# A change to a kernel

A Trainium2 kernel in raw Bass. Each change is traced through the code before it is run; then its result is given, and at the end why.

## The inputs

From the reference program:

~~~python
kernel_name = 'mk_adaln_d1_jaxref_r8_b87bcb'
_drawn_inputs = setup_inputs
def setup_inputs(seed: int=0):
    np.random.seed(seed)
    _w = jnp.asarray
    def _L0_attn_setup():
        import jax, jax.numpy as jnp
        import numpy as np
        NHEAD = 8
        ATTN_EPS = 1e-06
        LN_EPS = 1e-05
        def _layernorm(y, g, b):
            mu = jnp.mean(y, axis=-1, keepdims=True)
            var = jnp.var(y, axis=-1, keepdims=True)
            return (y - mu) * jax.lax.rsqrt(var + LN_EPS) * g + b
        key = jax.random.key(seed)
        ks = jax.random.split(key, 6)
        B, L, D = (2, 1024, 128)
        s = 1.0 / np.sqrt(D)
        return {'x': jax.random.normal(ks[0], (B, L, D), jnp.float32), 'Wq': jax.random.normal(ks[1], (D, D), jnp.float32) * s, 'Wm': jax.random.normal(ks[2], (D, D), jnp.float32) * s, 'W1': jax.random.normal(ks[3], (D, 2 * D), jnp.float32) * s, 'W2': jax.random.normal(ks[4], (2 * D, D), jnp.float32) * (1.0 / np.sqrt(2 * D)), 'g1': jnp.ones((D,), jnp.float32), 'b1': jnp.zeros((D,), jnp.float32), 'g2': jnp.ones((D,), jnp.float32), 'b2': jnp.zeros((D,), jnp.float32)}
    _L0_attn_in = _L0_attn_setup()
    def _L0_ffn_setup():
        import jax, jax.numpy as jnp
        import numpy as np
        key = jax.random.key(seed)
        k0, k1, k2, k3 = jax.random.split(key, 4)
        B, S, D, F, E = (8, 256, 128, 256, 8)
        x = jax.random.normal(k0, (B, S, D), dtype=jnp.float32)
        Wg = jax.random.normal(k1, (D, E), dtype=jnp.float32) * 0.02
        W1 = jax.random.normal(k2, (E, D, F), dtype=jnp.float32) * 0.02
        W2 = jax.random.normal(k3, (E, F, D), dtype=jnp.float32) * 0.02
        return {'x': x, 'Wg': Wg, 'W1': W1, 'W2': W2}
    _L0_ffn_in = _L0_ffn_setup()
    _L0_c = _w((lambda *s: np.random.randn(*s).astype(np.float32) * 0.05)(2, 128))
    _L0_wmod = _w((lambda *s: np.random.randn(*s).astype(np.float32) * 0.05)(128, 6 * 128) * 128 ** (-0.5))
    _d = {'L0_attn_x': _L0_attn_in['x'], 'L0_attn_Wq': _L0_attn_in['Wq'], 'L0_attn_Wm': _L0_attn_in['Wm'], 'L0_attn_W1': _L0_attn_in['W1'], 'L0_attn_W2': _L0_attn_in['W2'], 'L0_attn_g1': _L0_attn_in['g1'], 'L0_attn_b1': _L0_attn_in['b1'], 'L0_attn_g2': _L0_attn_in['g2'], 'L0_attn_b2': _L0_attn_in['b2'], 'L0_ffn_Wg': _L0_ffn_in['Wg'], 'L0_ffn_W1': _L0_ffn_in['W1'], 'L0_ffn_W2': _L0_ffn_in['W2'], 'L0_c': _L0_c, 'L0_wmod': _L0_wmod}
    _x0 = _d['L0_attn_x']
    _d['L0_attn_x'] = jax.random.normal(jax.random.fold_in(jax.random.key(seed), 1), (2, 2048, 128), dtype=_x0.dtype)
    del _x0
    return _d
def setup_inputs(seed=0):
    import zlib
    import numpy as np
    out = dict(_drawn_inputs(seed))
    spreads = {'L0_attn_g1': (1.0, 0.2),
     'L0_attn_b1': (0.0, 0.334),
     'L0_attn_g2': (1.0, 0.2),
     'L0_attn_b2': (0.0, 0.332)}
    factors = {'L0_ffn_Wg': 8.0, 'L0_ffn_W1': 8.0, 'L0_ffn_W2': 8.0}
    for name, (base, spread) in spreads.items():
        noise = np.random.default_rng([zlib.crc32(name.encode()), seed]).standard_normal(out[name].shape)
        drawn = base * np.exp(spread * noise) if base else spread * noise
        out[name] = jnp.asarray(drawn.astype(out[name].dtype))
    for name, factor in factors.items():
        out[name] = (out[name] * factor).astype(out[name].dtype)
    return out
~~~

## The kernel

This version passes the check below. Parts that the changes do not touch are left out, as marked.

~~~python
from contextlib import ExitStack
import concourse.bass as bass
from concourse import mybir
F32 = mybir.dt.float32
BF16 = mybir.dt.bfloat16
I32 = mybir.dt.int32
ALU = mybir.AluOpType
ACT = mybir.ActivationFunctionType
AX = mybir.AxisListType
P = 128
B, L, D = 2, 2048, 128
H, HD = 8, 16
E, F = 8, 256
CAP = B * L // E
TB = L // P
NT = B * TB
GT = 4
G = NT // GT
GB = G // B
W = GT * P
LN_EPS = 1e-5
ATTN_EPS = 1e-6
BITS = 3
HALF = 15
ROUNDS = HALF // BITS
NC = 2 ** BITS
DV = 5
MT = NT + E - 1
EARLY = 3
NJ = MT
R = 8
RW = 4
POOLQ = 3
NL = NJ // R * R
def build(nc, x, Wq, Wm, W1, W2, g1, b1, g2, b2, Wg, EW1, EW2, c, wmod, table, out):
    with ExitStack() as ctx:
        def sb(name, shape, dt=F32):
            return ctx.enter_context(nc.sbuf_tensor(name, shape, dt))
        def psum(name):
            return ctx.enter_context(nc.psum_tensor(name, [P, 512], F32))
        def sem(name):
            return ctx.enter_context(nc.semaphore(name))
# ... lines 43 to 55 left out
        before = sb("before", [P, P], BF16); onesb = sb("onesb", [P, P], BF16)
# ... lines 57 to 94 left out
        def take(name, width):
            at = used[name]
            used[name] = at + width
            return spaces[name][:, at:at + width]
        def bf16(words, width, *dims):
            v = words.bitcast(BF16)
            return v.rearrange("p (t c) -> p t c", c=width) if not dims else v.rearrange("p (t v c) -> p t v c", v=dims[0], c=width)
# ... lines 102 to 113 left out
        pT, pF, pQ0, pQ1, pH0, pH1, pG, pL = (psum(n) for n in ("pT", "pF", "pQ0", "pQ1", "pH0", "pH1", "pG", "pL"))
        pQ, pH, pGL = (pQ0, pQ1), (pH0, pH1), (pG, pL)
        names = """ld_mod ld_attn ld_moe consts
            silu_exp silu_done mod_cols cols_ready mod_rows rows_read wmT_ready wmT_done wmw1_ready wmx_done qb_ready prep_done rows_done
            stats1 rs1 xn1 tx hT_done q_ready neg_done exp_done feat_done tf ft_done gt_done acc_done
            ks_done gts_done kv_ready kvt_done mall_ready mall_done
            den_ready z_done qp_done tq qT_done y1_ready m1_ready relu0 relu1 y2_ready sq1 sq2 u1_done u2_done yr_done x1_done
            stats3 rs3 xn3 tx3 h2_done lg_ready
# ... lines 122 to 125 left out
        S = {n: sem(n) for n in names}
# ... lines 127 to 130 left out
        def bgroup(t, g):
            return t[:, g * GT:(g + 1) * GT, :]
        def row4(r):
            return r.unsqueeze(1).to_broadcast([P, GT, D])
# ... lines 135 to 157 left out
            def link(ins):
                nonlocal n
                n += 1
                ins.then_inc(S["pool"], 1)
                gp.wait_ge(S["pool"], n)
# ... lines 163 to 197 left out
            def rsqrt(dst, src, tmp, scale, eps, width):
                link(gp.tensor_scalar(tmp, src, scale, eps, ALU.mult, ALU.add))
                return gp.tensor_tensor(dst, tmp, neghalf[:, 0:width], ALU.pow)
            def rs_a(g):
                gp.wait_ge(S["stats1"], g + 1)
                rsqrt(rs[:, g, :], mv[:, g, :, 1], ve[:, g, :], 1.0, LN_EPS, GT).then_inc(S["rs1"], 1)
            def acc(g):
                b = g // GB
                gp.wait_ge(S["xn1"], g + 1)
                if g:
                    gp.wait_ge(S["acc_done"], g)
                link(gp.tensor_tensor(t1[:, :, :], xn[:, g], row4(rA[:, b, :]), ALU.mult))
                link(gp.tensor_tensor(t1[:, :, :], t1[:, :, :], row4(rD[:, b, :]), ALU.add))
                gp.tensor_tensor(bgroup(x_sb, g), bgroup(x_sb, g), t1[:, :, :], ALU.add).then_inc(S["acc_done"], 1)
# ... lines 212 to 216 left out
            def qprime(g):
                gp.wait_ge(S["z_done"], g + 1)
                if g >= 2:
                    gp.wait_ge(S["tq"], g - 1)
                gp.wait_ge(S["ft_done"], g + 1)
                gp.tensor_tensor(qp[:, g % 2, :].rearrange("p (t c) -> p t c", c=HD),
                                 bgroup(feat, g).rearrange("p t (h c) -> p (t h) c", c=HD),
                                 z[:, g % 2, :].unsqueeze(2).to_broadcast([P, GT * H, HD]), ALU.mult).then_inc(S["qp_done"], 1)
            def yrs(g):
                gp.wait_ge(S["sq1"], g + 1)
                gp.wait_ge(S["sq2"], g + 1)
                if g >= 2:
                    gp.wait_ge(S["x1_done"], g - 1)
                rsqrt(yr[:, g % 2, :], ssq[:, g % 2, :], yv[:, g % 2, :], 1.0 / D, LN_EPS, 2 * GT).then_inc(S["yr_done"], 1)
            def rs3(g):
                gp.wait_ge(S["stats3"], g + 1)
                rsqrt(rs[:, g, :], mv[:, g, :, 1], ve[:, g, :], 1.0, LN_EPS, GT).then_inc(S["rs3"], 1)
            def h2tok(g):
                gp.wait_ge(S["xn3"], g + 1)
                if g:
                    gp.wait_ge(S["h2t_done"], g)
                link(gp.tensor_tensor(t2[:, :, :], xn[:, g], row4(cbR[:, g // GB, :]), ALU.mult))
                gp.tensor_tensor(bgroup(h2, g), t2[:, :, :], row4(modr[:, g // GB, 3 * D:4 * D]), ALU.add).then_inc(S["h2t_done"], 1)
            for s in range(G + 6):
                if s < G:
                    qprime(s)
                if 0 <= s - 4 < G:
                    rs3(s - 4)
                if 0 <= s - 3 < G:
                    yrs(s - 3)
                if EARLY <= s - 2 < G:
                    acc(s - 2)
            for g in range(G):
                h2tok(g)
            gp.wait_ge(S["slot_ready"], 1)
            nq = NT // 4
            for q in range(POOLQ, 4):
                for t in range(q * nq, (q + 1) * nq):
                    last = gp.tensor_scalar(ohlo[:, t, :], iota[:, :], lo[:, t:t + 1], None, ALU.is_equal)
                last.then_inc(S["lo_ready"], 1)
            gp.wait_ge(S["slots_done"], 1)
            gp.wait_ge(S["tab_done"], 16 * 2 * G)
            def gather(j):
                gp.indirect_dma_start(row[:, j % R, :], None, table[:, :], bass.IndirectOffsetOnAxis(gidx[:, j:j + 1], 0),
                                      bounds_check=B * L - 1, oob_is_err=False).then_inc(gathered[j % R], 16)
            def scatter(j):
                gp.indirect_dma_start(out.rearrange("b l d -> (b l) d"), bass.IndirectOffsetOnAxis(sidx[:, j:j + 1], 0),
                                      o_sb[:, j % R, :], None, bounds_check=B * L - 1, oob_is_err=False).then_inc(scattered[j % R], 16)
            for k in range(R):
                gather(k)
            for j in range(NJ):
                gp.wait_ge(S["o_done"], j + 1)
                scatter(j)
                if j + R < NJ:
                    gather(j + R)
        @block.scalar
        def _(act):
            n = 0
            act.dma_start(cT[:, :], c.rearrange("b d -> d b"), allow_slow_non_contiguous=True).then_inc(S["ld_mod"], 16)
            for dst, src in ((wq[:, :], Wq), (wm[:, :], Wm), (w1[:, :], W1), (w2[:, :, :], W2.rearrange("(k p) d -> p k d", p=P)),
                             (wg[:, :], Wg)):
                act.dma_start(dst, src).then_inc(S["ld_attn"], 16)
            for n, r in enumerate((g1, b1, g2, b2)):
                act.dma_start(rows[:, n, :], r.partition_broadcast(P)).then_inc(S["ld_attn"], 16)
            act.wait_ge(S["ld_mod"], 32)
            act.activation(ec[:, :], cT[:, :], ACT.Exp, scale=-1.0).then_inc(S["silu_exp"], 1)
            act.wait_ge(S["cols_ready"], 1)
            def a_hT(g):
                b = g // GB
                act.wait_ge(S["tx"], g + 1)
                if g >= 2:
                    act.wait_ge(S["q_ready"], g - 1)
                act.activation(hT[:, g % 2, :], pT[:, :], ACT.Identity, bias=colm[:, 0, b:b + 1],
                               scale=colm[:, 1, b:b + 1]).then_inc(S["hT_done"], 1)
            def a_exp(g):
                act.wait_ge(S["q_ready"], g + 1)
                if g >= 2:
                    act.wait_ge(S["feat_done"], g - 1)
                act.activation(ex[:, g % 2, :], pQ[g % 2][:, :], ACT.Relu, scale=-1.0).then_inc(S["neg_done"], 1)
                act.wait_ge(S["neg_done"], g + 1)
                act.activation(ex[:, g % 2, :], ex[:, g % 2, :], ACT.Exp, scale=-1.0).then_inc(S["exp_done"], 1)
            def a_ft(g):
                act.wait_ge(S["tf"], g + 1)
                act.copy(bgroup(feat, g), pF[:, :].rearrange("p (t d) -> p t d", d=D)).then_inc(S["ft_done"], 1)
            def a_kv(b):
                act.wait_ge(S["gt_done"], GB * (b + 1))
                act.copy(gts[:, b, :], pGL[b][:, 0:P]).then_inc(S["gts_done"], 1)
                act.wait_ge(S["mall_ready"], b + 1)
                act.copy(mall[:, b, :], pH1[:, 0:D + F]).then_inc(S["mall_done"], 1)
            for s in range(G + 3):
                if s < G:
                    a_hT(s)
                if s == 0:
                    act.wait_ge(S["mod_rows"], 1)
                    lv = pL[:, :].rearrange("p (b n) -> p b n", b=B)
                    for b in range(B):
                        act.copy(modr[:, b, 0:4 * D], pH[b][:, :])
                    act.activation(cbR[:, :, :], lv[:, :, 0:D], ACT.Identity, bias=ones[:, 0:1])
                    act.copy(modr[:, :, 4 * D:5 * D], lv[:, :, D:2 * D]).then_inc(S["rows_read"], 1)
                if 0 <= s - 1 < G:
                    a_exp(s - 1)
                if 0 <= s - 2 < G:
                    a_ft(s - 2)
                if s == GB + 3:
                    a_kv(0)
            a_kv(1)
            def a_qT(g):
                act.wait_ge(S["tq"], g + 1)
                if g >= 2:
                    act.wait_ge(S["m1_ready"], g - 1)
                act.copy(qT[:, g % 2, :], pF[:, :]).then_inc(S["qT_done"], 1)
            def a_relu(g):
                act.wait_ge(S["m1_ready"], g + 1)
                if g >= 2:
                    act.wait_ge(S["y2_ready"], g - 1)
                act.activation(hid[:, g % 2, 0, :], pH0[:, :], ACT.Relu).then_inc(S["relu0"], 1)
            def a_square(g, k, ready, done):
                act.wait_ge(S[ready], g + 1)
                if g >= 2:
                    act.wait_ge(S["yr_done"], g - 1)
                for t in range(GT):
                    last = act.activation(sqj[:, g % 2, k * GT + t, :], pQ[k][:, t * D:(t + 1) * D], ACT.Square,
                                          accum_out=ssq[:, g % 2, k * GT + t:k * GT + t + 1])
                last.then_inc(S[done], 1)
            def a_h2(g):
                b = g // GB
                act.wait_ge(S["tx3"], g + 1)
                if g >= 2:
                    act.wait_ge(S["lg_ready"], g - 1)
                act.activation(h2T[:, g % 2, :], pT[:, :], ACT.Identity, bias=colm[:, 2, b:b + 1],
                               scale=colm[:, 3, b:b + 1]).then_inc(S["h2_done"], 1)
            for s in range(G + 7):
                if 0 <= s - 6 < G:
                    a_h2(s - 6)
                if 0 <= s - 1 < G:
                    a_qT(s - 1)
                if 0 <= s - 2 < G:
                    a_square(s - 2, 0, "y1_ready", "sq1")
                    a_relu(s - 2)
                if 0 <= s - 3 < G:
                    a_square(s - 3, 1, "y2_ready", "sq2")
            act.wait_ge(S["lmax"], 1)
            act.activation(pe_[:, :, :, :].rearrange("p b e t -> p (b e t)"), m1[:, :, :, :].rearrange("p b e t -> p (b e t)"),
                           ACT.Exp).then_inc(S["exp2"], 1)
            for n in range(2 * ROUNDS):
                act.wait_ge(S["ncur_ready"], n + 1)
                keys = khi if n < ROUNDS else klo
                for j in range(DV, NC):
                    last = act.activation(junk[:, j, :], keys[:, :], ACT.Sign, bias=ncur[:, j - DV:j - DV + 1],
                                          accum_out=cnt[:, j:j + 1])
                last.then_inc(S["acounts"], 1)
            def a_xt(j, k):
                act.wait_ge(S["xt_ready"], j + 1)
                act.copy(xt[:, k % 2, :], (pT, pF)[k % 2][:, 0:P]).then_inc(S["xt_done"], 1)
            def a_w(j, k):
                e = act.value_load(eid[0:1, j], min_val=0, max_val=E - 1)
                act.copy(wcur[:, k:k + 1, 0:F], ew[:, bass.ds(e, 1), 0:F]).then_inc(S["w_done"], 1)
            def a_gelu(j, k):
                act.wait_ge(S["up_ready"], j + 1)
                act.activation(eh[:, k % 2, :], pH[k % 2][:, 0:F], ACT.Gelu).then_inc(S["eh_done"], 1)
            act.wait_ge(S["slots_done"], 1)
            act.wait_ge(S["ld_moe"], 48)
            a_w(slice(0, 1), 0)
            a_xt(0, 0)
            a_w(slice(1, 2), 1)
            with act.Fori(0, NL, R) as i:
                for k in range(R):
                    a_gelu(i + k, k)
                    a_xt(i + (k + 1), k + 1)
                    a_w(bass.ds(i + (k + 2), 1), (k + 2) % RW)
            for j in range(NL, NJ):
                a_gelu(j, j)
                if j + 1 < NJ:
                    a_xt(j + 1, j + 1)
                if j + 2 < NJ:
                    a_w(slice(j + 2, j + 3), (j + 2) % RW)
        @block.tensor
        def _(te):
            te.wait_ge(S["consts"], 1)
            te.wait_ge(S["silu_done"], 1)
            te.wait_ge(S["ld_mod"], 32)
            for n, j in enumerate((0, 1, 3, 4)):
                mm = te.matmul(pG[:, 2 * n:2 * n + 2], wmod_sb[:, j * D:(j + 1) * D], siluT[:, :], start=True, stop=True)
            mm.then_inc(S["mod_cols"], 1)
            te.wait_ge(S["silu_done"], 2)
            def p_tx(g):
                te.wait_ge(S["xn1"], g + 1)
                if g >= 1:
                    te.wait_ge(S["hT_done"], g)
                for t in range(GT):
                    mm = te.transpose(pT[:, t * P:(t + 1) * P], xn[:, g, t, :], ident[:, :])
                mm.then_inc(S["tx"], 1)
            def p_q(g):
                te.wait_ge(S["hT_done"], g + 1)
                if g >= 2:
                    te.wait_ge(S["feat_done"], g - 1)
                te.matmul(pQ[g % 2][:, :], wq[:, :], hT[:, g % 2, :], start=True, stop=True).then_inc(S["q_ready"], 1)
            def p_tf(g):
                te.wait_ge(S["feat_done"], g + 1)
                if g >= 1:
                    te.wait_ge(S["ft_done"], g)
                for t in range(GT):
                    mm = te.transpose(pF[:, t * P:(t + 1) * P], featT[:, (g * GT + t) * P:(g * GT + t + 1) * P], ident[:, :])
                mm.then_inc(S["tf"], 1)
            def p_gt(g):
                b = g // GB
                te.wait_ge(S["ft_done"], g + 1)
                for t in range(GT):
                    mm = te.matmul(pGL[b][:, 0:P], xn[:, g, t, :], feat[:, g * GT + t, :],
                                   start=(g % GB == 0 and t == 0), stop=(g % GB == GB - 1 and t == GT - 1))
                mm.then_inc(S["gt_done"], 1)
            def p_kv(b):
                te.wait_ge(S["gts_done"], b + 1)
                te.wait_ge(S["ks_done"], b + 1)
                te.wait_ge(S["rows_read"], 1)
                te.matmul(pH0[:, 0:P], wqm[:, b, :], gts[:, b, :], start=True, stop=False)
                te.matmul(pH0[:, 0:P], qbias[:, b, :], kdiag[:, b, :], start=False, stop=True).then_inc(S["kv_ready"], 1)
                te.wait_ge(S["kvt_done"], b + 1)
                if b:
                    te.wait_ge(S["mall_done"], b)
                te.matmul(pH1[:, 0:D + F], kvt[:, b, :], wmx[:, :], start=True, stop=True).then_inc(S["mall_ready"], 1)
            for s in range(G + 3):
                if s < G:
                    p_tx(s)
                if s == 0:
                    for b in range(B):
                        te.matmul(pH[b][:, 0:512], siluB[:, b, :], wmod_sb[:, 0:512], start=True, stop=True)
                    for b in range(B):
                        mm = te.matmul(pL[:, b * 256:(b + 1) * 256], siluB[:, b, :], wmod_sb[:, 512:768], start=True, stop=True)
                    mm.then_inc(S["mod_rows"], 1)
                    te.wait_ge(S["ld_attn"], 16 * 9)
                    te.transpose(pF[:, 0:P], wm[:, :], ident[:, :]).then_inc(S["wmT_ready"], 1)
                    te.wait_ge(S["cols_ready"], 1)
                    for b in range(B):
                        mm = te.matmul(pG[:, b * P:(b + 1) * P], saB[:, b, :], wq[:, :], start=True, stop=True)
                    mm.then_inc(S["qb_ready"], 1)
                if 0 <= s - 1 < G:
                    p_q(s - 1)
                if s == 1:
                    te.wait_ge(S["wmT_done"], 1)
                    te.matmul(pF[:, 0:F], wmT[:, :], w1[:, :], start=True, stop=True).then_inc(S["wmw1_ready"], 1)
                if s == 2:
                    te.wait_ge(S["wmx_done"], 1)
                if 0 <= s - 2 < G:
                    p_tf(s - 2)
                if s == 3:
                    te.wait_ge(S["prep_done"], 1)
                if 0 <= s - 3 < G:
                    if s - 3 == GB:
                        te.wait_ge(S["rows_read"], 1)
                    p_gt(s - 3)
                if s == GB + 3:
                    p_kv(0)
            p_kv(1)
            def p_den(g):
                b = g // GB
                if g >= 1:
                    te.wait_ge(S["z_done"], g)
                for t in range(GT):
                    mm = te.matmul(pG[:, t * H:(t + 1) * H], featT[:, (g * GT + t) * P:(g * GT + t + 1) * P],
                                   ksel[:, b, :], start=True, stop=True)
                mm.then_inc(S["den_ready"], 1)
            def p_tq(g):
                te.wait_ge(S["qp_done"], g + 1)
                if g >= 1:
                    te.wait_ge(S["qT_done"], g)
                for t in range(GT):
                    mm = te.transpose(pF[:, t * P:(t + 1) * P], qp[:, g % 2, t * P:(t + 1) * P], ident[:, :])
                mm.then_inc(S["tq"], 1)
            def p_y1(g):
                b = g // GB
                te.wait_ge(S["qT_done"], g + 1)
                if g % GB == 0:
                    te.wait_ge(S["mall_done"], b + 1)
                if g >= 1:
                    te.wait_ge(S["u1_done"], g)
                for t in range(GT):
                    mm = te.matmul(pQ0[:, t * D:(t + 1) * D], qT[:, g % 2, t * P:(t + 1) * P], mall[:, b, 0:D],
                                   start=True, stop=True)
                mm.then_inc(S["y1_ready"], 1)
                if g >= 1:
                    te.wait_ge(S["relu0"], g)
                    te.wait_ge(S["relu1"], g)
                for f in range(2):
                    mm = te.matmul(pH[f][:, :], mall[:, b, D + f * P:D + (f + 1) * P], qT[:, g % 2, :], start=True, stop=True)
                mm.then_inc(S["m1_ready"], 1)
            def p_y2(g):
                te.wait_ge(S["relu0"], g + 1)
                te.wait_ge(S["relu1"], g + 1)
                if g >= 1:
                    te.wait_ge(S["u2_done"], g)
                for t in range(GT):
                    for f in range(2):
                        mm = te.matmul(pQ1[:, t * D:(t + 1) * D], hid[:, g % 2, f, t * P:(t + 1) * P], w2[:, f, :],
                                       start=(f == 0), stop=(f == 1))
                mm.then_inc(S["y2_ready"], 1)
            def p_tx3(g):
                te.wait_ge(S["xn3"], g + 1)
                if g >= 1:
                    te.wait_ge(S["h2_done"], g)
                for t in range(GT):
                    mm = te.transpose(pT[:, t * P:(t + 1) * P], xn[:, g, t, :], ident[:, :])
                mm.then_inc(S["tx3"], 1)
            def p_lg(g):
                te.wait_ge(S["h2_done"], g + 1)
                for t in range(GT):
                    k = g * GT + t
                    mm = te.matmul(pL[:, k * E:(k + 1) * E], h2T[:, g % 2, t * P:(t + 1) * P], wg[:, :], start=True, stop=True)
                mm.then_inc(S["lg_ready"], 1)
            for s in range(G + 8):
                if s < G:
                    p_den(s)
                if 0 <= s - 1 < G:
                    p_tq(s - 1)
                if 0 <= s - 6 < G:
                    p_tx3(s - 6)
                if 0 <= s - 2 < G:
                    p_y1(s - 2)
                if 0 <= s - 3 < G:
                    p_y2(s - 3)
                if 0 <= s - 7 < G:
                    p_lg(s - 7)
            te.wait_ge(S["probs"], 1)
            for b in range(B):
                mm = te.transpose(pT[:, b * P:(b + 1) * P], pr[:, b, :, :].rearrange("p e t -> p (e t)"), ident[:, :])
            mm.then_inc(S["prt_ready"], 1)
            for n in range(2 * ROUNDS):
                if n:
                    te.wait_ge(S["digits"], 2 * n)
                te.matmul(pG[:, DV - 1:NC - 1], ones[:, :], c16[:, :], start=True, stop=False, skip_group_check=True)
                te.wait_ge(S["acounts"], n + 1)
                te.matmul(pG[:, DV - 1:NC - 1], half16[:, :], cnt[:, DV:NC], start=False, stop=True, skip_group_check=True)
                te.wait_ge(S["counts"], n + 1)
                te.matmul(pG[:, 0:DV - 1], same16[:, :], cnt[:, 1:DV], start=True, stop=True,
                          skip_group_check=True).then_inc(S["totals"], 1)
            te.wait_ge(S["diagT"], 1)
            te.matmul(pG[:, 0:P], ones[:, :], thd[:, :], start=True, stop=True).then_inc(S["thr_ready"], 1)
            te.wait_ge(S["gt_ready"], 1)
            te.matmul(pF[:, 0:B * P], onesb[:, :], gt_b[:, :, :, :].rearrange("p b e t -> p (b e t)"),
                      start=True, stop=True).then_inc(S["cgt_ready"], 1)
            te.wait_ge(S["rsum_ready"], 1)
            te.matmul(pL[:, 0:B * E], before[:, :], rsum[:, :, :].rearrange("p b e -> p (b e)"), start=True, stop=False,
                      skip_group_check=True)
            te.matmul(pL[:, E:2 * E], onesb[:, :], rsum[:, 0, :], start=False, stop=True,
                      skip_group_check=True).then_inc(S["base_ready"], 1)
            te.wait_ge(S["rank_ready"], 1)
            te.matmul(pL[:, 0:B * E], before[:, :], rsum[:, :, :].rearrange("p b e -> p (b e)"), start=True, stop=False,
                      skip_group_check=True)
            te.matmul(pL[:, E:2 * E], onesb[:, :], rsum[:, 0, :], start=False, stop=True, skip_group_check=True)
            for b in range(B):
                mm = te.matmul(pL[:, 2 * E:3 * E], onesb[:, :], rsum[:, b, :], start=(b == 0), stop=(b == B - 1),
                               skip_group_check=True)
            mm.then_inc(S["rbase_ready"], 1)
            for t in range(NT):
                q = t // (NT // 4)
                te.wait_ge(S["hi_ready"], q + 1)
                if q >= POOLQ:
                    te.wait_ge(S["lo_ready"], q - POOLQ + 1)
                mm = te.matmul(pG[:, 0:2 * NJ], ohlo[:, t, :], ohi[:, t, :, :].rearrange("p v j -> p (v j)"),
                               start=(t == 0), stop=(t == NT - 1))
            mm.then_inc(S["inv_ready"], 1)
            te.wait_ge(S["ohw_ready"], 1)
            for t in range(NT):
                mm = te.matmul(pL[:, 0:3 * NJ], ohlo[:, t, :], ohw[:, t, :, :].rearrange("p v j -> p (v j)"),
                               start=(t == 0), stop=(t == NT - 1))
            mm.then_inc(S["inv_ready"], 1)
            def p_xt(j, n, k):
                te.wait_ge(gathered[k % R], n)
                te.transpose((pT, pF)[k % 2][:, 0:P], row[:, k % R, 0:D], ident[:, :]).then_inc(S["xt_ready"], 1)
            def p_up(j, k):
                te.wait_ge(S["w_done"], j + 1)
                te.wait_ge(S["xt_done"], j + 1)
                for f in range(2):
                    mm = te.matmul(pH[k % 2][:, f * P:(f + 1) * P], wcur[:, k % RW, f * P:(f + 1) * P], xt[:, k % 2, :],
                                   start=True, stop=True)
                mm.then_inc(S["up_ready"], 1)
            def p_down(j, js, k):
                e = te.value_load(eid[0:1, js], min_val=0, max_val=E - 1)
                te.wait_ge(S["eh_done"], j + 1)
                te.wait_ge(S["y_free"], j + 1)
                for f in range(2):
                    mm = te.matmul(pQ[k % 2][:, 0:D], eh[:, k % 2, f * P:(f + 1) * P], ew[:, bass.ds(e, 1), F + f * D:F + (f + 1) * D],
                                   start=(f == 0), stop=(f == 1))
                mm.then_inc(S["y_ready"], 1)
            te.wait_ge(S["ld_moe"], 48)
            p_xt(0, 16, 0)
            with te.Fori(0, NL // R) as i:
                for k in range(R):
                    p_up(i * R + k, k)
                    p_xt(i * R + (k + 1), i * 16 + (16 if k < R - 1 else 32), k + 1)
# ... lines 607 to 613 left out
        def _(ve_):
            dve = ve_
            n = 0
            def link(ins):
                nonlocal n
                n += 1
                ins.then_inc(S["dve"], 1)
                dve.wait_ge(S["dve"], n)
            def stats(g, ready):
                for t in range(GT):
                    last = dve.bn_stats(bn[:, g, t, :], x_sb[:, g * GT + t, :])
                link(last)
                for t in range(GT):
                    last = dve.bn_aggr(mv[:, g, t, :], bn[:, g, t, :])
                return last.then_inc(S[ready], 1)
            def normalise(g):
                for t in range(GT):
                    last = dve.tensor_scalar(xn[:, g, t, :], x_sb[:, g * GT + t, :], mv[:, g, t, 0:1],
                                             rs[:, g, t:t + 1], ALU.subtract, ALU.mult)
                return last
            def v_stats1(g):
                dve.wait_ge(ld_x[g], 16)
                stats(g, "stats1")
            def v_xn1(g):
                dve.wait_ge(S["rs1"], g + 1)
                normalise(g).then_inc(S["xn1"], 1)
            def v_feat(g):
                dve.wait_ge(S["exp_done"], g + 1)
                dve.scalar_tensor_tensor(featT[:, g * W:(g + 1) * W], pQ[g % 2][:, :], 0.0, ex[:, g % 2, :], ALU.max, ALU.add,
                                         accum_out=ksp[:, g:g + 1]).then_inc(S["feat_done"], 1)
# ... lines 644 to 655 left out
            dve.wait_ge(S["mod_cols"], 1)
            link(dve.tensor_copy(colm[:, :, :].rearrange("p j b -> p (j b)"), pG[:, 0:8]))
            dve.tensor_scalar(colm[:, 1, :], colm[:, 1, :], 1.0, None, ALU.add)
            link(dve.tensor_scalar(colm[:, 3, :], colm[:, 3, :], 1.0, None, ALU.add))
            dve.tensor_scalar(saB[:, 0, :], ones[:, :], colm[:, 0, 0:1], None, ALU.mult)
            dve.tensor_scalar(saB[:, 1, :], ones[:, :], colm[:, 0, 1:2], None, ALU.mult).then_inc(S["cols_ready"], 1)
            dve.wait_ge(S["cols_ready"], 1)
            v_stats1(1)
            v_stats1(2)
            v_xn1(1)
            def prep_weights():
                dve.wait_ge(S["ld_attn"], 16 * 9)
                dve.wait_ge(S["wmT_ready"], 1)
                dve.tensor_copy(wmT[:, :], pF[:, 0:P]).then_inc(S["wmT_done"], 1)
                dve.reduce_sum(rowm[:, 0:1], wm[:, :], AX.X)
                link(dve.reduce_sum(rowm[:, 1:3], w2[:, :, :], AX.X))
                link(dve.tensor_scalar(rowm[:, 0:3], rowm[:, 0:3], -1.0 / D, None, ALU.mult))
                dve.tensor_scalar(wmx[:, 0:D], wm[:, :], rowm[:, 0:1], None, ALU.add)
                for k in range(2):
                    dve.tensor_scalar(w2[:, k, :], w2[:, k, :], rowm[:, 1 + k:2 + k], None, ALU.add)
                for b in range(B):
                    dve.tensor_scalar(wqm[:, b, :], wq[:, :], colm[:, 1, b:b + 1], None, ALU.mult)
                dve.wait_ge(S["qb_ready"], 1)
                dve.tensor_copy(qbias[:, :, :].rearrange("p b d -> p (b d)"), pG[:, 0:2 * P]).then_inc(S["prep_done"], 1)
            def prep_wmw1():
                dve.wait_ge(S["wmw1_ready"], 1)
                dve.tensor_copy(wmx[:, D:D + F], pF[:, 0:F]).then_inc(S["wmx_done"], 1)
            def prep_rows():
                link(dve.tensor_tensor(bsum[:, :], rows[:, 1, :], rows[:, 3, :], ALU.add))
                def clamp(dst, v):
                    link(dve.tensor_scalar(sgn[:, :, :], v, 0.0, 2.0, ALU.is_ge, ALU.mult))
                    link(dve.scalar_tensor_tensor(dst, sgn[:, :, :], 1.0, v, ALU.subtract, ALU.mult))
                    link(dve.tensor_scalar(dst, dst, 0.25, None, ALU.max))
                    link(dve.scalar_tensor_tensor(dst, sgn[:, :, :], 1.0, dst, ALU.subtract, ALU.mult))
                dve.wait_ge(S["rows_read"], 1)
                clamp(gaR[:, :, :], modr[:, :, 2 * D:3 * D])
                link(dve.tensor_tensor(rD[:, :, :], modr[:, :, 0:D], bsum[:, :].unsqueeze(1).to_broadcast([P, B, D]), ALU.add))
                link(dve.tensor_tensor(rD[:, :, :], rD[:, :, :], gaR[:, :, :], ALU.mult))
                dve.scalar_tensor_tensor(rA[:, :, :], modr[:, :, D:2 * D], 1.0, gaR[:, :, :], ALU.add, ALU.mult)\
                   .then_inc(S["rows_done"], 1)
                return clamp
            def prep_gb(clamp):
                for dst, n in ((rB, 0), (rC, 2)):
                    last = dve.tensor_tensor(dst[:, :, :], rows[:, n, :].unsqueeze(1).to_broadcast([P, B, D]), gaR[:, :, :],
                                             ALU.mult)
                last.then_inc(S["rows_done"], 1)
                clamp(gbR[:, :, :], modr[:, :, 4 * D:5 * D])
                dve.tensor_tensor(dgb[:, :], gbR[:, 1, :], gbR[:, 0, :], ALU.subtract)
            def v_ksum(b):
                dve.wait_ge(S["feat_done"], GB * (b + 1))
                link(dve.reduce_sum(ksum[:, b:b + 1], ksp[:, b * GB:(b + 1) * GB], AX.X))
                dve.tensor_scalar(ksel[:, b, :], same16[:, 0:P:HD], ksum[:, b:b + 1], None, ALU.mult)
                dve.tensor_scalar(kdiag[:, b, :], ident[:, :], ksum[:, b:b + 1], None, ALU.mult).then_inc(S["ks_done"], 1)
            def v_kvt(b):
                dve.wait_ge(S["kv_ready"], b + 1)
                dve.tensor_tensor(kvt[:, b, :], pH0[:, 0:P], same16[:, :], ALU.mult).then_inc(S["kvt_done"], 1)
            for s in range(G + 1):
                if 0 <= s - 1 < G:
                    v_feat(s - 1)
                if s + 3 < G:
                    v_stats1(s + 3)
                if s + 2 < G:
                    v_xn1(s + 2)
                if s == 0:
                    prep_weights()
                if s == 1:
                    prep_wmw1()
                    clamp = prep_rows()
                if s == GB + 1:
                    v_ksum(0)
                if s == G:
                    prep_gb(clamp)
                if s == GB + 3:
                    v_kvt(0)
            v_ksum(1)
            v_kvt(1)
            def v_z(g):
                dve.wait_ge(S["den_ready"], g + 1)
                if g >= 2:
                    dve.wait_ge(S["qp_done"], g - 1)
                link(dve.tensor_scalar(z[:, g % 2, :], pG[:, 0:GT * H], ATTN_EPS, None, ALU.add))
                dve.reciprocal(z[:, g % 2, :], z[:, g % 2, :]).then_inc(S["z_done"], 1)
            def v_relu(g):
                dve.wait_ge(S["m1_ready"], g + 1)
                if g >= 2:
                    dve.wait_ge(S["y2_ready"], g - 1)
                dve.tensor_scalar(hid[:, g % 2, 1, :], pH1[:, :], 0.0, None, ALU.max).then_inc(S["relu1"], 1)
            def v_u1(g):
                dve.wait_ge(S["sq1"], g + 1)
                dve.tensor_tensor(u1[:, g % 3], pQ0[:, :].rearrange("p (t d) -> p t d", d=D), row4(rB[:, g // GB, :]),
                                  ALU.mult).then_inc(S["u1_done"], 1)
            def v_u2(g):
                dve.wait_ge(S["sq2"], g + 1)
                dve.tensor_tensor(u2[:, g % 2], pQ1[:, :].rearrange("p (t d) -> p t d", d=D), row4(rC[:, g // GB, :]),
                                  ALU.mult).then_inc(S["u2_done"], 1)
            def v_x1(g):
                dve.wait_ge(S["yr_done"], g + 1)
                dve.wait_ge(S["acc_done"], g + 1)
                for u, n in ((u1[:, g % 3], 0), (u2[:, g % 2], GT)):
                    for t in range(GT):
                        x1 = x_sb[:, g * GT + t, :]
                        last = dve.scalar_tensor_tensor(x1, u[:, t, :], yr[:, g % 2, n + t:n + t + 1], x1, ALU.mult, ALU.add)
                    if n == 0:
                        link(last)
                last.then_inc(S["x1_done"], 1)
                dve.wait_ge(S["x1_done"], g + 1)
                stats(g, "stats3")
            def v_xn3(g):
                dve.wait_ge(S["rs3"], g + 1)
                if g == 0:
                    dve.wait_ge(S["gt_done"], G)
                normalise(g).then_inc(S["xn3"], 1)
            for s in range(G + 6):
                if s < G:
                    v_z(s)
                if 0 <= s - 5 < G:
                    v_xn3(s - 5)
                if 0 <= s - 2 < G:
                    v_relu(s - 2)
                    v_u1(s - 2)
                if 0 <= s - 4 < G:
                    v_x1(s - 4)
                if 0 <= s - 3 < G:
                    v_u2(s - 3)
            def flat(t):
                return t[:, :, :, :].rearrange("p b e t -> p (b e t)")
            def over_e(t, op, src):
                return dve.tensor_reduce(t, src.rearrange("p b e t -> p b t e"), AX.X, op)
            def b_et(t):
                return t[:, :, :].unsqueeze(2).to_broadcast([P, B, E, TB])
            def be_(t):
                return t[:, :, :].unsqueeze(3).to_broadcast([P, B, E, TB])
            def mul(o, a, b):
                return dve.tensor_tensor(o, a, b, ALU.mult)
            dve.wait_ge(S["lg_ready"], G)
            lg = pL[:, 0:NT * E].rearrange("p (b t e) -> p b e t", b=B, e=E)
            link(over_e(mx[:, :, :], ALU.max, lg))
            for b in range(B):
                last = dve.tensor_tensor(m1[:, b], lg[:, b], mx[:, b, :].unsqueeze(1).to_broadcast([P, E, TB]), ALU.subtract)
            last.then_inc(S["lmax"], 1)
            dve.wait_ge(S["exp2"], 1)
            link(over_e(sm[:, :, :], ALU.add, pe_[:, :, :, :]))
            link(dve.reciprocal(sm[:, :, :], sm[:, :, :]))
            for b in range(B):
                last = dve.tensor_tensor(pr[:, b], pe_[:, b], sm[:, b, :].unsqueeze(1).to_broadcast([P, E, TB]), ALU.mult)
            last.then_inc(S["probs"], 1)
            dve.wait_ge(S["prt_ready"], 1)
            link(dve.tensor_copy(prT[:, :], pT[:, 0:B * P]))
            bits = prT[:, :].bitcast(I32)
            link(dve.tensor_scalar(ki[:, :], bits, HALF, None, ALU.logical_shift_right))
            link(dve.tensor_copy(khi[:, :], ki[:, :]))
            link(dve.tensor_scalar(ki[:, :], bits, (1 << HALF) - 1, None, ALU.bitwise_and))
            link(dve.tensor_copy(klo[:, :], ki[:, :]))
            def search(keys, k):
                link(dve.tensor_scalar(cur[:, k, :], jc[:, :], steps[:, 0:1], None, ALU.mult))
                for r in range(ROUNDS):
                    n = k * ROUNDS + r
                    if n:
                        dve.wait_ge(S["totals"], n)
                    dve.tensor_scalar(ncur[:, :], cur[:, k, DV:NC], -1.0, 0.5, ALU.mult, ALU.add).then_inc(S["ncur_ready"], 1)
                    for j in range(1, DV):
                        last = dve.tensor_scalar(junk[:, j, :], keys, cur[:, k, j:j + 1], None, ALU.is_ge, ALU.add,
                                                 accum_out=cnt[:, j:j + 1])
                    last.then_inc(S["counts"], 1)
                    dve.scalar_tensor_tensor(pre[:, :], jc[:, :], steps[:, r + 1:r + 2],
                                             cur[:, k, 0:1].to_broadcast([P, NC]), ALU.mult, ALU.add)
                    dve.wait_ge(S["totals"], n + 1)
                    dve.tensor_scalar(dig[:, :], pG[:, 0:NC - 1], CAP - 0.5, None, ALU.is_ge, ALU.add,
                                      accum_out=digit[:, :]).then_inc(S["digits"], 1)
                    dve.wait_ge(S["digits"], 2 * n + 1)
                    dve.scalar_tensor_tensor(cur[:, k, :], digit[:, 0:1].to_broadcast([P, NC]),
                                             steps[:, r:r + 1], pre[:, :], ALU.mult, ALU.add).then_inc(S["digits"], 1)
                    dve.wait_ge(S["digits"], 2 * n + 2)
            search(khi[:, :], 0)
            link(dve.tensor_scalar(khi[:, :], khi[:, :], cur[:, 0, 0:1], 65536.0, ALU.subtract, ALU.mult))
            link(dve.tensor_tensor(klo[:, :], khi[:, :], klo[:, :], ALU.add))
            search(klo[:, :], 1)
            link(dve.tensor_copy(thi[:, :], cur[:, :, 0]))
            link(dve.tensor_scalar(thi[:, 0:1], thi[:, 0:1], HALF, None, ALU.logical_shift_left))
            link(dve.tensor_tensor(thi[:, 0:1], thi[:, 0:1], thi[:, 1:2], ALU.bitwise_or))
            dve.tensor_scalar(thd[:, :], ident[:, :], thi[:, 0:1].bitcast(F32), None, ALU.mult).then_inc(S["diagT"], 1)
            dve.wait_ge(S["thr_ready"], 1)
            link(dve.tensor_copy(thr[:, :], pG[:, 0:P]))
            tb = thr[:, :].unsqueeze(1).to_broadcast([P, B, P])
            pf = pr[:, :, :, :].rearrange("p b e t -> p b (e t)")
            dve.tensor_tensor(gt_b[:, :, :, :].rearrange("p b e t -> p b (e t)"), pf, tb, ALU.is_gt).then_inc(S["gt_ready"], 1)
            link(dve.tensor_tensor(eq[:, :, :, :].rearrange("p b e t -> p b (e t)"), pf, tb, ALU.is_equal))
            link(dve.tensor_tensor_scan(flat(scan), segmask[:, :], flat(eq), 0.0, ALU.mult, ALU.add))
            dve.tensor_copy(rsum[:, :, :], scan[:, :, :, TB - 1]).then_inc(S["rsum_ready"], 1)
            dve.wait_ge(S["rsum_ready"], 1)
            link(dve.tensor_tensor(flat(scan), flat(scan), flat(eq), ALU.subtract))
# ... lines 847 to 937 left out
            def finish(j, n, js, k):
                dve.scalar_tensor_tensor(gsel[:, k % 4, :], dgb[:, :], flag[:, js], gbR[:, 0, :], ALU.mult, ALU.add)\
                   .then_inc(S["gsel_done"], 1)
                dve.wait_ge(S["y_ready"], j + 1)
                dve.wait_ge(S["gsel_done"], j + 1)
                dve.scalar_tensor_tensor(yw[:, k % 4, :], pQ[k % 2][:, 0:D], wslot[:, js], gsel[:, k % 4, :], ALU.mult, ALU.mult)\
                   .then_inc(S["y_free"], 1)
                dve.wait_ge(S["y_free"], j + 3)
                if n is not None:
                    dve.wait_ge(scattered[k % R], n)
                dve.tensor_tensor(o_sb[:, k % R, :], yw[:, k % 4, :], row[:, k % R, D:2 * D], ALU.add).then_inc(S["o_done"], 1)
# ... lines 949 to 957 left out
_INS = ['L0_attn_x', 'L0_attn_Wq', 'L0_attn_Wm', 'L0_attn_W1', 'L0_attn_W2', 'L0_attn_g1', 'L0_attn_b1', 'L0_attn_g2',
        'L0_attn_b2', 'L0_ffn_Wg', 'L0_ffn_W1', 'L0_ffn_W2', 'L0_c', 'L0_wmod']
def kernel(**inputs):
# ... lines 961 to 966 left out
    for name in _INS:
        a = _np.ascontiguousarray(inputs[name])
        arrays[f"in_{name}_dram"] = a
        args.append(nc.dram_tensor(f"in_{name}_dram", a.shape, _mybir.dt.from_np(a.dtype), kind="ExternalInput").ap())
    table = nc.dram_tensor("table_dram", (B * L, 2 * D), F32, kind="Internal").ap()
    out = nc.dram_tensor("out_dram", (B, L, D), F32, kind="ExternalOutput").ap()
# ... lines 973 to 976 left out
~~~

## The check

Each version is built for the chip and then run in the instruction-level simulator with its race detector on. The run must end, and the outputs must be finite and agree with the reference within bounds. A version can fail by a data race, a semaphore race, a deadlock, NaN or inf, wrong values, a read of memory that it has not written, or a refusal by the build. The simulator fills memory that was never written with NaN and refuses most reads of bytes that still belong to an earlier tile.

## Change 1, to the kernel above

~~~diff
--- before.py
+++ after.py
@@ -298,9 +298,10 @@
             def a_ft(g):
                 act.wait_ge(S["tf"], g + 1)
                 act.copy(bgroup(feat, g), pF[:, :].rearrange("p (t d) -> p t d", d=D)).then_inc(S["ft_done"], 1)
-            def a_kv(b):
+            def a_gts(b):
                 act.wait_ge(S["gt_done"], GB * (b + 1))
                 act.copy(gts[:, b, :], pGL[b][:, 0:P]).then_inc(S["gts_done"], 1)
+            def a_mall(b):
                 act.wait_ge(S["mall_ready"], b + 1)
                 act.copy(mall[:, b, :], pH1[:, 0:D + F]).then_inc(S["mall_done"], 1)
             for s in range(G + 3):
@@ -318,8 +319,9 @@
                 if 0 <= s - 2 < G:
                     a_ft(s - 2)
                 if s == GB + 3:
-                    a_kv(0)
-            a_kv(1)
+                    a_gts(0)
+                    a_mall(0)
+            a_gts(1)
             def a_qT(g):
                 act.wait_ge(S["tq"], g + 1)
                 if g >= 2:
@@ -350,6 +352,8 @@
                     a_h2(s - 6)
                 if 0 <= s - 1 < G:
                     a_qT(s - 1)
+                if s == 1:
+                    a_mall(1)
                 if 0 <= s - 2 < G:
                     a_square(s - 2, 0, "y1_ready", "sq1")
                     a_relu(s - 2)
@@ -467,7 +471,6 @@
                     p_gt(s - 3)
                 if s == GB + 3:
                     p_kv(0)
-            p_kv(1)
             def p_den(g):
                 b = g // GB
                 if g >= 1:
@@ -528,6 +531,8 @@
                     p_den(s)
                 if 0 <= s - 1 < G:
                     p_tq(s - 1)
+                if s == 1:
+                    p_kv(1)
                 if 0 <= s - 6 < G:
                     p_tx3(s - 6)
                 if 0 <= s - 2 < G:
@@ -728,7 +733,6 @@
                 if s == GB + 3:
                     v_kvt(0)
             v_ksum(1)
-            v_kvt(1)
             def v_z(g):
                 dve.wait_ge(S["den_ready"], g + 1)
                 if g >= 2:
@@ -768,6 +772,8 @@
             for s in range(G + 6):
                 if s < G:
                     v_z(s)
+                if s == 1:
+                    v_kvt(1)
                 if 0 <= s - 5 < G:
                     v_xn3(s - 5)
                 if 0 <= s - 2 < G:
~~~

### Trace

1. The hunks, in diff order.
   - ACT, `a_kv` is split: `a_gts(b)` reads `pGL[b]`, writes `gts` and increments `gts_done`. `a_mall(b)` waits on `mall_ready`, reads `pH1[:, 0:384]`, writes `mall[:, b]` and increments `mall_done`.
   - ACT, first loop: at `s == GB + 3` both run for b=0. After the loop only `a_gts(1)` runs.
   - ACT, second loop: `a_mall(1)` sits at `s == 1`, after `a_qT(0)`.
   - PE, `p_kv(1)` leaves the gap between the loops and goes to `s == 1`, after `p_tq(0)`. It touches `pH0`, `pH1`, `gts_done`, `ks_done`, `rows_read`, `kvt_done`, `mall_done`, `kv_ready` and `mall_ready`.
   - DVE, `v_kvt(1)` goes to `s == 1`, after `v_z(1)`. It reads `pH0` and writes `kvt[:, 1]`.
   - Constants: TB=16, NT=32, GT=4, G=8, GB=4.

2. ACT split for b=0. At s=7 `a_gts(0)` waits for `gt_done` 4, and `a_mall(0)` then waits for `mall_ready` 1. This is the old instruction order, so nothing moves for b=0. PE's `p_kv(0)` at its s=7 supplies `mall_ready` 1 after `te.wait_ge(S["kvt_done"], b + 1)`, and DVE's `v_kvt(0)` is still at its s=7. This part is unchanged.

3. Can the new order deadlock?
   - PE: `p_den(0)` has no wait for g=0 and gives `den_ready` 1. `p_den(1)` needs `z_done` 1. `p_tq(0)` needs `qp_done` 1. `p_kv(1)` follows.
   - DVE: after `v_ksum(1)` (`ks_done` 2), `v_z(0)` needs `den_ready` 1 and gives `z_done` 1. `v_z(1)` needs `den_ready` 2. `v_kvt(1)` needs `kv_ready` 2.
   - GpSimd: `qprime(0)` needs `z_done` 1 and `ft_done` 1 and gives `qp_done` 1.
   - ACT: `a_gts(1)` needs `gt_done` 8, from `p_gt(7)` in PE's first loop. `a_qT(0)` needs `tq` 1. `a_mall(1)` needs `mall_ready` 2.
   - PE in `p_kv(1)` needs `gts_done` 2, `ks_done` 2, `rows_read` 1, then `kvt_done` 2 and `mall_done` 1. All of their producers stand ahead of any wait on PE's later output. There is no cycle.

4. `p_den(0)` now starts without the `p_kv(1)` waits. Is `pG` free, and are its operands written? `pG` was last read by `a_gts(0)`, and `p_kv(0)` waited for `gts_done` 1. `ksel[:, 0]` is written ahead of `kdiag[:, 0]`, whose increment gives `ks_done` 1, also waited on by `p_kv(0)`. The next user of b=1, `p_den(4)`, comes after `p_kv(1)` and its `ks_done` 2. `a_gts(1)` reads `pL`, another bank. Closed.

5. `p_tq(0)` overwrites `pF` with no `qT_done` wait at g=0. The last reader of `pF` was `a_ft(7)`. PE's own `p_gt(7)` has `te.wait_ge(S["ft_done"], g + 1)` with value 8, so that read is over. Removing the wait on `gts_done` 2 costs nothing here.

6. `pH0` inside `p_kv(1)`. Its previous reader was `v_kvt(0)`, and `p_kv(0)` waited for `kvt_done` 1. The new reader `v_kvt(1)` waits for `kv_ready` 2. The next PE write to `pH0` is `p_y1(0)` with f=0, and PE has by then passed `te.wait_ge(S["kvt_done"], b + 1)` with value 2. Ordered on both sides.

7. `pH1` inside `p_kv(1)`. The write waits for `mall_done` 1, so `a_mall(0)` has finished. The reader `a_mall(1)` waits for `mall_ready` 2. The write-then-read side is ordered. What orders the read against the next write?

8. The next PE write to `pH1` comes at s=2 in `p_y1(0)`: `te.matmul(pH[f][:, :], mall[...], qT[...], start=True, stop=True)` with f=1. PE's waits between the `mall_ready` increment and that matmul are:
   - `p_den(2)`: `z_done` 2.
   - `p_tq(1)`: `qp_done` 2 and `qT_done` 1.
   - `p_y1(0)`: `qT_done` 1. Since `g % GB == 0` with b=0, it also waits for `mall_done` 1.
   - The waits `u1_done`, `relu0` and `relu1` are all under `if g >= 1:` and do not exist for g=0.

9. Does any of these cover `a_mall(1)`, which gives `mall_done` 2?
   - `mall_done` 1 is met by `a_mall(0)`.
   - `qT_done` 1 comes from `a_qT(0)`. In the old order ACT ran `a_kv(1)` first, and the ScalarE queue is strict FIFO as the Trainium skill's PSUM page states, so `qT_done` 1 came behind the `pH1` read. In the new order `a_qT(0)` stands ahead of `a_mall(1)`, so `qT_done` 1 says nothing about it.
   - `z_done` 2 comes from `v_z(1)`, which needs only `den_ready` 2 and stands ahead of `v_kvt(1)` on DVE.
   - `qp_done` 2 comes from `qprime(1)`, which needs `z_done` 2 and `ft_done` 2 and has no `tq` wait at g=1.
   - None leads to the ACT read.

10. Could the other direction order the pair, write before read? `a_mall(1)` waits only for `mall_ready` 2, which is incremented before `p_y1(0)`. It does not. The ACT read of `pH1[:, 0:384]` and the PE write of the whole `pH1` are therefore unordered. They cover the same bytes in one bank and all quadrants. The Trainium skill's PSUM page says such an access by two engines at once is a collision that the hardware does not arbitrate, and that PSUM must be guarded by a semaphore per bank and quadrant. The gap is short too: after the `mall_ready` increment PE has `p_den(2)`, `p_tq(1)` and four y1 matmuls to run, but a detector that goes by ordering needs no actual overlap.

11. Remaining uses of `mall`. `p_y1(4)` waits for `mall_done` 2 before it reads `mall[:, 1]`, so the late write is covered for readers. `p_y1(0)` to `p_y1(3)` read `mall[:, 0]`, disjoint from `mall[:, 1]` as far as printed. `wmx`, `kvt` and `gts` are read later than before. Their placement and any sharing of bytes with `qp`, `qT` or `z` lie in the lines left out, so nothing is claimed there.

12. Other counts. `a_qT(0)` writes `qT` from `pF` under `tq` 1, and its reader `p_y1(0)` waits for it. The `n` of DVE's `link` counts trace order, and `v_kvt` calls no `link`, so no value shifts. Each semaphore keeps its number of increments, with one incrementing engine for each one touched. No semaphore race appears.

13. Weighing. The schedule can finish and the operands are unchanged in kind. The one fault is that `qT_done` 1 used to stand in for `mall_done` 2 and no longer does, which leaves `a_mall(1)`'s read of `pH1` open to `p_y1(0)`'s write. The missing order holds on every schedule. Wrong values in `mall[:, 1]` would only follow from an actual overlap, so a data race on `pH1` is the forecast.

Verdict before the run: it fails with a data race (chance of passing: 4 in 100).

### Result

The version failed with a data race.

~~~text
PsumBankConflict: PSUM bank conflict (core 0): PE WRITE(pH1) and the earlier Activation READ(pH1) both use PSUM bank 5, partitions 0-31, and nothing orders them: the earlier instruction is Activation instruction #52 and engine PE is only synchronized with Activation instructions through #51.
Prior Instruction I-773 : ACT TensorCopy wait:S[mall_ready]>=2 out=[dt.float32@mall_set+384:[[768, 128], [1, 384]]] in=[dt.float32@pH1_set:[[512, 128], [1, 384]]]  update:S[mall_done]++1
Current Instruction I-1558 :  PE Matmult out=[dt.float32@pH1_set:[[512, 128], [1, 512]]] in=[dt.float32@qT_set:[[1024, 128], [1, 512]], dt.float32@mall_set+256:[[768, 128], [1, 128]]] start_tensor_calc=True stop_tensor_calc=True tile_size=(128, 128) tile_position=(0, 0)  update:S[m1_ready]++1
~~~

## Trying a fix

Trace steps 7 to 10 found this fault. ACT #52 is `a_mall(1)`; through `qT_done` 1, PE reaches only #51, `a_qT(0)`. Before `p_y1(0)` writes `pH1`, bank 5, PE needs `mall_done` 2, since its printed wait requires only 1.

~~~diff
--- before.py
+++ after.py
@@ -498,4 +498,6 @@
                                    start=True, stop=True)
                 mm.then_inc(S["y1_ready"], 1)
+                if g == 0:
+                    te.wait_ge(S["mall_done"], B)
                 if g >= 1:
                     te.wait_ge(S["relu0"], g)
~~~

`mall_done` 2 completes the `pH1` read before `p_y1(0)` writes the bank. `a_mall(1)` needs only `mall_ready` 2, which PE gives earlier in `p_kv(1)`, so no cycle appears. The moved blocks and the y1 matmuls keep their places, and no increment changes. `pH0` is already covered by `kvt_done` 2. What remains is a hidden conflict over SBUF bytes shared in left-out lines by operands of the later `p_kv(1)`; a pass is likely. Chance of passing: 91 in 100.

The patched version passed the check.

The pass confirms that `mall_done` 2 closes the reported `pH1` conflict and shows no hidden conflict; the patched version was not run on a chip. The patch cures the fault and keeps the reordering. It gives up the overlap of the f=0 matmul into `pH0` with `a_mall(1)`, since the wait stands ahead of both f matmuls. Placing `a_mall(1)` ahead of `a_qT(0)` on ACT would also order the pair.

## Why change 1 failed

Two engines that touch one PSUM bank and quadrant must be ordered. The rule comes from the message and the Trainium skill's PSUM page, which adds that on an overlap the chip raises an error and colliding reads return mostly wrong data. In the passing kernel `a_kv(1)` stood ahead of `a_qT(0)` in ScalarE's FIFO queue, and that order protected the read. Whether they overlap in time on a chip: not run.

The trace in hindsight. The forecast was right, and by the true cause. Steps 8 and 9 decided it.

One sentence of step 13 is false: wrong values in `mall[:, 1]` do not need an actual overlap, since a PE write that finished before a late `a_mall(1)` read would also give them. The forecast does not rest on it. Step 10's list of PE work before the write leaves out the f=0 matmul into `pH0`, which changes nothing.

Step 11 left open the placement of `wmx`, `kvt`, `gts`, `qp`, `qT` and `z`, which rests on left-out lines, and claimed nothing. The patched version keeps the reordering and passes, which supports the closings of steps 3 to 6 on deadlock, `pG`, `pF` and `pH0` in the simulator. The trace named no second fault, and the run of the patched version showed none.

To carry over. When a read of PSUM or SBUF is moved behind another instruction on its engine's queue, check which waits of the next writer of that bank or of those bytes were met by that other instruction's increment, especially on first trips where guards such as `if g >= 1:` drop the remaining waits.
